# A change to a kernel

A Trainium2 kernel in raw Bass. Each change is traced through the code before it is run; then its result is given, and at the end why.

## The inputs

The reference program's inputs, by name, type and shape:

~~~text
L0_attn_x: float32 [4, 256, 256]
L0_attn_q_w: float32 [256, 256]
L0_attn_kv_w: float32 [128, 256]
L0_attn_c_w: float32 [256, 256]
L0_ffn_router_weight: float32 [8, 256]
L0_ffn_gate_up_proj: float32 [8, 352, 256]
L0_ffn_down_proj: float32 [8, 256, 176]
L0_ffn_sh_gate_w: float32 [704, 256]
L0_ffn_sh_up_w: float32 [704, 256]
L0_ffn_sh_down_w: float32 [256, 704]
L0_ffn_shared_gate_w: float32 [1, 256]
L0_c: float32 [4, 256]
L0_wmod: float32 [256, 1536]
L1_attn_Wq: float32 [256, 256]
L1_attn_Wk: float32 [256, 256]
L1_attn_Wv: float32 [256, 256]
L1_attn_Wo: float32 [256, 256]
L1_ffn_expert_wealth: float32 [8]
L1_ffn_conf_W: float32 [8, 256]
L1_ffn_conf_b: float32 [8]
L1_ffn_base_gate: float32 [256, 896]
L1_ffn_base_up: float32 [256, 896]
L1_ffn_base_down: float32 [896, 256]
L1_ffn_gate_A: float32 [8, 256, 64]
L1_ffn_gate_B: float32 [8, 64, 896]
L1_ffn_up_A: float32 [8, 256, 64]
L1_ffn_up_B: float32 [8, 64, 896]
L1_ffn_down_A: float32 [8, 896, 64]
L1_ffn_down_B: float32 [8, 64, 256]
L1_c: float32 [4, 256]
L1_wmod: float32 [256, 1536]
~~~

## The kernel

This version passes the check below. Parts that the changes do not touch are left out, as marked.

~~~python
from contextlib import ExitStack
import numpy as np
import concourse.bass as bass
from concourse import mybir
F32, F32R, BF16, U32 = mybir.dt.float32, mybir.dt.float32r, mybir.dt.bfloat16, mybir.dt.uint32
ACT = mybir.ActivationFunctionType
ALU = mybir.AluOpType
AX = mybir.AxisListType.X
P = 128
B, S, D = 4, 256, 256
TB = S // P
DC = D // P
NH, HD = 16, 16
NKV = [4, 16]
QK = [(NH + n) * HD for n in NKV]
QKV = [(NH + 2 * n) * HD for n in NKV]
NPART = 6
E = 8
I0, ISH = 176, 704
H0 = E * I0 + ISH
HC0 = -(-H0 // P)
I1, R1 = 896, 64
IC1 = I1 // P
RC1 = E * R1 // P
NMX = NH // 4 + NH // 2
# ... lines 26 to 29 left out
ATT, FFN = 0, 1
PARTS = [(0, 0), (0, 1), (1, 0)]
def rows0(i):
    return min(P, H0 - i * P)
def plan():
    jobs = []
    state = {"ring": list(range(8)), "at": 0}
    def job(kind, *key, n=1, banks=None):
        if banks is None:
            banks = []
            for _ in range(n):
                banks.append(state["ring"][state["at"] % len(state["ring"])])
                state["at"] += 1
        jobs.append((kind, key, banks))
    def ring(banks):
        state["ring"], state["at"] = banks, 0
    def norm(L, half, b):
        job("ln", L, half, b, banks=[])
    def values(L, b):
        for j in range(TB):
            job("v", L, b, j)
    def stack(L, b, j):
        for i in range(2):
            job("stq", L, b, j, i)
        for i in range(-(-NKV[L] // 8)):
            job("stk", L, b, j, i)
    def maxima(L, b, lo, hi):
        for i in range(lo, hi):
            if i < NH // 4:
                job("mx0", L, b, i)
            else:
                job("mx1", L, b, i - NH // 4)
        if hi == NMX:
            job("mp", L, b, banks=[])
# ... lines 64 to 86 stand in the diff
            if (u, first) in ((5, False), (7, True)):
                j = int(first)
                job("qk", L, b + 2, j)
# ... lines 90 to 109 left out
    def attention(L):
        units = NH // 2
        for g in range(B * units + 1):
# ... lines 113 to 125 stand in the diff
            norm(1, ATT, 0)
        if i == 2:
            job("xT", 1, ATT, 0)
# ... lines 129 to 131 left out
        if i == 5:
            values(1, 0)
            norm(1, ATT, 1)
        if i in (6, 7):
# ... lines 136 to 176 stand in the diff
            ring([0, 1, 2, 3, 4, 5])
            job("wT", L, 0)
            job("wT", L, 1)
            for h in range(B // 2):
                for i in range(HC0):
                    n = h * HC0 + i
                    if n + 1 < 2 * HC0:
                        job("w0hi", n + 1, banks=[])
                    job("g", h, i)
                    if n + 1 < 2 * HC0:
# ... lines 187 to 192 stand in the diff
                        for b in (2, 3):
                            if i == 4 * b - 6:
                                norm(L, FFN, b)
# ... lines 196 to 205 left out
                    job("s0", n, banks=[])
                job("dn0", h, HC0 - 2, banks=[6, 7])
                if h == 0:
# ... lines 209 to 225 stand in the diff
            job("base", 0, 0)
            job("wT", L, 0)
            job("base", 0, 1)
# ... lines 229 to 231 left out
            for b in range(B):
                for i in range(IC1):
# ... lines 234 to 244 left out
                        job("hp", b, i, k, banks=[])
                    if i + 2 < IC1:
                        job("base", b, i + 2)
# ... lines 248 to 266 stand in the diff
INPUTS = [
    ("x", (P, B * TB, D), F32), ("cT", (P, 2, DC, B), F32), ("wmod0", (P, DC, 6 * D), F32), ("wmod1", (P, DC, 6 * D), F32),
    ("wqkv0", (P, DC, QKV[0]), F32), ("wo0", (P, DC, D), F32),
# ... lines 270 to 281 left out
def build(nc, dram, out):
# ... lines 283 to 285 left out
    owner, before = {}, {}
    seen = {}
    finished = 0
    for n, (kind, key, banks) in enumerate(jobs):
# ... lines 290 to 296 left out
        if kind in ("da", "dn0"):
# ... lines 298 to 301 left out
        before[n] = {owner[k] for k in banks if k in owner and owner[k] != count_as}
        for k in banks:
            owner[k] = count_as
    with ExitStack() as ctx:
        def sb(name, shape, dt):
            return ctx.enter_context(nc.sbuf_tensor(name, shape, dt))
        def sem(name):
            return ctx.enter_context(nc.semaphore(name))
# ... lines 310 to 314 left out
        modT = sb("modT", [P, 2, 8, B], F32)
# ... lines 316 to 339 left out
        WB = DC * 2 * H0 + HC0 * D
        wreg = sb("expert_weights", [P, WB], F32)
        def carve(region, at, shape, dt=F32):
            n = int(np.prod(shape))
            words = n * (2 if dt == BF16 else 4) // 4
            v = region[:, at:at + words]
            if dt != F32:
                v = v.bitcast(dt)
            names = "abcde"[:len(shape)]
            if len(shape) > 1:
                v = v.rearrange(f"p ({' '.join(names)}) -> p {' '.join(names)}",
                                **dict(zip(names, shape)))
            return v, at + words
        wgu0, at = carve(wreg, 0, (DC, 2, H0))
        wd0, _ = carve(wreg, at, (HC0, D))
        wbase1, at = carve(wreg, 0, (DC, 2, I1))
        wa1, at = carve(wreg, at, (DC, 2, E * R1))
        wb1, at = carve(wreg, at, (RC1, 2, I1))
# ... lines 358 to 361 left out
        wdb1, _ = carve(areg, 0, (RC1, D))
# ... lines 363 to 365 left out
        mT = sb("max_T", [3 * NH, 2, S], BF16)
        AR = 28736
        with nc.sbuf_tensor("arena", [P, AR], F32) as arena:
            pass
        with ExitStack() as first:
            def sb1(name, shape, dt):
                return first.enter_context(nc.sbuf_tensor(name, shape, dt))
# ... lines 373 to 378 left out
        with ExitStack() as second:
            def sb2(name, shape, dt):
                return second.enter_context(nc.sbuf_tensor(name, shape, dt))
# ... lines 382 to 387 left out
        vpad, at = carve(arena, 0, (2, TB, NH, P))
        qk_at = at
        qT, at = carve(arena, at, (2, NH, S), BF16)
        kT, at = carve(arena, at, (2, NH, S), BF16)
        pr_at = at
        pr, at = carve(arena, at, (2, 3 * S))
        qs, at = carve(arena, at, (2, 2 * NH, NPART, HD), BF16)
        qkr, at = carve(arena, at, (2, 2 * NH, HD))
        rot, at = carve(arena, at, (2 * NH, HD))
        rot2, at = carve(arena, at, (2 * NH, HD))
        aT, at = carve(arena, at, (2, DC, S))
        rs, at = carve(arena, at, (S,))
        small["wqkv1"], at = carve(arena, at, (DC, QKV[1]))
        small["wo1"], at = carve(arena, at, (DC, D))
        for name in ("msel", "wsel0"):
            rows, *shape = next(s for n, s, _ in INPUTS if n == name)
            v, at = carve(arena, at, shape, BF16)
            small[name] = v[0:rows]
        assert at <= AR, at
        wmod, at = carve(arena, qk_at, (2, DC, 6 * D))
        modr = [carve(arena, w, (6 * D,))[0] for w in (at, pr_at)]
        kt_at = qk_at + NH * S
        hid0, _ = carve(arena, kt_at + 2 * 2 * D, (2, 2 * S))
        s0, _ = carve(arena, pr_at, (2, 2 * S))
        base, at = carve(arena1, 0, (2, 2, S))
        hw, at = carve(arena1, at, (IC1, S))
        selb, at = carve(arena1, at, (2, RC1, S), BF16)
        wkb, at = carve(arena1, at, (2, S))
        sl1, at = carve(arena1, at, (2, S))
        wda1, at = carve(arena1, at, (IC1, E * R1))
        wd1, at = carve(arena1, at, (IC1, D))
        gu1, _ = carve(arena1, at, (2, 2, S))
        tk, at = carve(arena1, at, (RC1, S))
        xt, _ = carve(arena1, at, (2, 2, S))
        tk1, _ = carve(arena1, at, (RC1, S))
        uw, at = carve(arena1, at, (2, S))
        hk, at = carve(arena1, at, (2, S))
        assert at <= AR1, (at, AR1)
        pt = ctx.enter_context(nc.psum_tensor("psum", [P, 8, 512], F32))
# ... lines 427 to 433 stand in the diff
        vpad_ready, mhalf_ready = sem("vpad_ready"), sem("mhalf_ready")
        roped = sem("roped")
        parts_ready = sem("parts_ready")
        stack_ready = sem("stack_ready")
        max_ready = sem("max_parts_ready")
        diff_ready, sig_ready = sem("diff_ready"), sem("sig_ready")
        z_ready, conf_ready = sem("z_ready"), sem("conf_ready")
        wparts_ready = sem("wparts_ready")
        hthi_ready, htlo_ready = sem("hthi_ready"), sem("htlo_ready")
        w0hi_ready, w0lo_ready = sem("w0hi_ready"), sem("w0lo_ready")
        d0hi_ready, d0lo_ready = sem("d0hi_ready"), sem("d0lo_ready")
        h0hi_ready, h0lo_ready = sem("h0hi_ready"), sem("h0lo_ready")
        silu1 = sem("silu1_ready")
        uw_ready = sem("uw_ready")
# ... lines 448 to 454 stand in the diff
        out_ready, stored = sem("out_ready"), sem("stored")
        dve_step, act_step, pool_step = sem("dve_step"), sem("act_step"), sem("pool_step")
        def after_pe(eng, kind, key):
            eng.wait_ge(pe_jobs, order[kind, key])
        def after(eng, kind, key):
            eng.wait_ge(done[kind], nth[kind, key] + 1)
        def need(eng, *names):
            for n in names:
                eng.wait_ge(loaded[n], 16)
        def chain(eng, s):
            count = [0]
            def link(ins):
                count[0] += 1
                ins.then_inc(s, 1)
                eng.wait_ge(s, count[0])
            return link
        def step_of(L, half, b):
            return (2 * L + half) * B + b
# ... lines 473 to 478 left out
        def slot(L, b):
            return (b + L) % 2
# ... lines 481 to 486 left out
        def _(sp):
            def load(name, dst):
                sp.dma_start(dst, dram[name]).then_inc(loaded[name], 16)
# ... lines 490 to 501 stand in the diff
            load("wd0", wd0)
            for name in ("wqkv1", "wo1", "wr1", "bw", "wsel1"):
                load_small(name)
            after_pe(sp, "dn0", (1, HC0 - 1))
            load("wdb1", wdb1)
            load("wbase1", wbase1)
            load("wa1", wa1)
            load("wb1", wb1)
            after(sp, "op", (1, B - 1))
            load("wda1", wda1)
            load("wd1", wd1)
            for b in range(B):
                sp.wait_ge(out_ready, b + 1)
                sp.dma_start(out.rearrange("b (j p) d -> p (b j) d", p=P)[:, b * TB:(b + 1) * TB, :],
                             x[:, b * TB:(b + 1) * TB, :]).then_inc(stored, 16)
            sp.wait_ge(stored, 16 * B)
        @block.tensor
        def _(pe):
            mm = nc.tensor.matmul
            for n, (kind, key, banks) in enumerate(jobs):
                if not banks:
                    continue
                for k, kk in sorted(before[n]):
                    pe.wait_ge(done[k], nth[k, kk] + 1)
# ... lines 526 to 542 stand in the diff
                    L, b = key
                    need(pe, "identf")
                    pe.wait_ge(gates_ready, L + 1)
                    last = mm(pb, small["identf"][0:B, b:b + 1].broadcast_to((B, P)),
                              gate4[:, L, :, :].rearrange("p g d -> p (g d)"), start=True, stop=True)
                elif kind == "xT":
                    L, half, b = key
                    st = step_of(*key)
                    need(pe, "identf")
                    pe.wait_ge(xn_ready, st + 1)
                    for c in range(DC):
                        for j in range(TB):
                            last = nc.tensor.transpose(pb[:, c * S + j * P:c * S + (j + 1) * P],
                                                       xn[:, st % 2, j, c * P:(c + 1) * P],
                                                       small["identf"][:, :])
                elif kind in ("qk", "v"):
# ... lines 559 to 563 left out
                    for c in range(DC):
                        last = mm(pb[:, 0:hi - lo], hT[:, st % 2, c, j * P:(j + 1) * P],
                                  small[f"wqkv{L}"][:, c, lo:hi], start=c == 0, stop=c == DC - 1)
                elif kind in ("stq", "stk"):
# ... lines 568 to 572 left out
                    for h in range(nh):
                        last = nc.tensor.transpose(
                            ptb[0:NPART * HD, banks[0], h * P:(h + 1) * P],
                            qs[:, tok(L, b, j) % 2, h0 + h, :, :].rearrange("p s d -> p (s d)"),
# ... lines 577 to 587 stand in the diff
                       small["maskQ"][:, :].unsqueeze(1).broadcast_to((P, nh, P)),
                       start=True, stop=False, skip_group_check=True)
                    for q in range(nh):
                        h = i * nh + q
                        last = mm(pb[:, q * nk:(q + 1) * nk],
# ... lines 593 to 595 left out
                elif kind == "mT":
                    L, b = key
                    pe.wait_ge(max_ready, L * B + b + 1)
                    for j in range(TB):
                        last = nc.tensor.transpose(
# ... lines 601 to 683 left out
                elif kind == "dn0":
                    h, i = key
                    n = h * HC0 + i
                    pe.wait_ge(d0lo_ready, n + 1)
                    pe.wait_ge(h0lo_ready, n + 1)
                    for t in range(2 * TB):
                        for a, (w, d) in enumerate(PARTS):
                            last = mm(pt[:, banks[t // TB], t % TB * D:(t % TB + 1) * D],
                                      h0s[0:rows0(i), n % 2, d, t * P:(t + 1) * P], wd0s[0:rows0(i), n % 2, w, :],
                                      start=i == 0 and t % TB == 0 and a == 0,
                                      stop=i == HC0 - 1 and t % TB == TB - 1 and a == len(PARTS) - 1,
                                      skip_group_check=True)
                elif kind == "dn":
# ... lines 697 to 709 stand in the diff
                    need(pe, "wbase1")
                    for g in range(2):
                        for c in range(DC):
                            last = mm(pb[:, g * S:(g + 1) * S], wbase1[:, c, g, i * P:(i + 1) * P],
                                      hT[:, st % 2, c, :], start=c == 0, stop=c == DC - 1)
                elif kind == "sel":
# ... lines 716 to 719 left out
                    for i in range(2):
                        last = mm(pb[:, i * S:(i + 1) * S], small["wsel1"][:, k * RC1 + 2 * q + i, :],
                                  wT[0:2 * E + 6, b % 2, :], start=True, stop=True)
                elif kind == "wk":
                    b, = key
                    for k in range(2):
                        last = mm(pb[:, k * S:(k + 1) * S], small["wsel1"][:, 2 * RC1 + k, :],
                                  wT[0:2 * E + 6, b % 2, :], start=True, stop=True)
                elif kind == "xa":
                    b, c2 = key
                    st = step_of(1, FFN, b)
                    need(pe, "wa1")
                    for g in range(2):
                        for c in range(DC):
                            last = mm(pb[:, g * S:(g + 1) * S], wa1[:, c, g, c2 * P:(c2 + 1) * P],
                                      hT[:, st % 2, c, :], start=c == 0, stop=c == DC - 1)
                elif kind == "lora":
# ... lines 737 to 742 stand in the diff
                        for t, (c, w, h) in enumerate(terms):
                            last = mm(pb[:, g * S:(g + 1) * S], wbs[:, n % 2, w, c, g, :],
# ... lines 745 to 760 left out
        def _(act):
            need(act, "cT")
            for L in range(2):
                nc.scalar.activation(scT[:, L, :, :], small["cT"][:, L, :, :], ACT.Silu).then_inc(silu_ready, 1)
            for kind, key, banks in jobs:
                pb = pt[:, banks[0], :] if banks else None
                def copy_out(dst, src, kind=kind, key=key):
                    nc.scalar.activation(dst, src, ACT.Copy).then_inc(done[kind], 1)
                if kind == "gb":
                    L, b = key
                    after_pe(act, kind, key)
                    if L == 1:
                        after(act, "dn0", (b // 2,))
                    copy_out(gate[:, b, :, :], pb.rearrange("p (g d) -> p g d", g=2))
# ... lines 775 to 781 stand in the diff
                        if half2 == ATT:
                            after_pe(act, "v", (L2, b2, TB - 1))
# ... lines 784 to 788 left out
                    for c in range(DC):
                        ins = nc.scalar.activation(hT[:, st % 2, c, :], pb[:, c * S:(c + 1) * S], ACT.Identity,
                                                   bias=modT[:, L, 4 * half + c, b:b + 1],
                                                   scale=modT[:, L, 4 * half + 2 + c, b:b + 1])
                    ins.then_inc(done[kind], 1)
# ... lines 794 to 819 left out
                elif kind == "stq":
                    L, b, j, i = key
                    after_pe(act, kind, key)
                    if b >= 2 and j == 0 and i == 0:
# ... lines 824 to 829 stand in the diff
                    if b >= 2:
                        after_pe(act, "T", (L, b - 2, NH // 2 - 1))
                    copy_out(mT[:, slot(L, b), :], ptb[0:3 * NH, banks[0], 0:S])
                elif kind == "T":
# ... lines 834 to 841 left out
                    nc.scalar.activation(pr[:, n % 2, :], src, ACT.Exp, scale=SCALE).then_inc(done[kind], 1)
# ... lines 843 to 957 left out
        def _(dve):
            link = chain(dve, dve_step)
            vec = nc.vector
            def layer_stats(st):
                b = st % B
                if st:
                    dve.wait_ge(stats_ready, st)
                for j in range(TB):
                    ins = vec.bn_stats(stats[:, j, :], x[:, b * TB + j, :])
                link(ins)
                for j in range(TB):
                    ins = vec.bn_aggr(mv[:, st % 8, j, :], stats[:, j, :])
                ins.then_inc(stats_ready, 1)
            def residual(kind, L, half, b, bank, last=True):
                after(dve, "gb", (L, b))
                ins = vec.tensor_tensor(tmp[:, :, :], pt[:, bank, :].rearrange("p (j d) -> p j d", j=TB),
                                        gate[:, b, half, :].unsqueeze(1).broadcast_to((P, TB, D)), ALU.mult)
                if last:
                    ins.then_inc(done[kind], 1)
                    dve.wait_ge(done[kind], nth[kind, (b // 2,) if kind == "dn0" else (L, b)] + 1)
                else:
                    link(ins)
                xb = x[:, b * TB:(b + 1) * TB, :]
                ins = vec.tensor_tensor(xb, xb, tmp[:, :, :], ALU.add)
                if L == 1 and half == FFN:
                    ins.then_inc(out_ready, 1)
                    return
                link(ins)
                layer_stats(step_of(L, half, b) + B)
            def bf16_parts(src, rest, dst):
                link(vec.tensor_copy(dst(0), src))
# ... lines 989 to 1017 stand in the diff
                    dve.wait_ge(rstd_ready, st + 1)
                    if st >= 2:
                        q = st - 2
                        after_pe(dve, "xT", (q // (2 * B), q // B % 2, q % B))
                    for j in range(TB):
                        ins = vec.tensor_scalar(xn[:, st % 2, j, :], x[:, b * TB + j, :],
                                                mv[:, st % 8, j, 0:1], rstd[:, st % 8, j:j + 1],
                                                ALU.subtract, ALU.mult)
                    ins.then_inc(xn_ready, 1)
                elif kind == "rope":
# ... lines 1028 to 1041 left out
                    vec.tensor_tensor(o2[:, :, hh:HD], r[:, :, 0:hh], sn[:, :, hh:HD], ALU.mult).then_inc(roped, 1)
# ... lines 1043 to 1049 left out
                    link(vec.tensor_copy(st_[:, 0:nh, 0, :], o))
                    link(vec.tensor_tensor(o2, o, st_[:, 0:nh, 0, :], ALU.subtract))
                    link(vec.tensor_copy(st_[:, 0:nh, 1, :], o2))
# ... lines 1053 to 1067 stand in the diff
                    nh = 512 // (P * (j + 1))
                    after_pe(dve, kind, key)
                    vec.tensor_reduce(mx[:, slot(L, b), j, i * nh:(i + 1) * nh], pb.rearrange("p (h k) -> p h k", h=nh),
                                      AX, ALU.max).then_inc(done[kind], 1)
                elif kind == "mp":
# ... lines 1073 to 1076 left out
                    bf16_parts(mx[:, slot(L, b), :, :], mrest[:, :, :],
                               lambda s: mparts[:, slot(L, b), :, s, :]).then_inc(max_ready, 1)
# ... lines 1079 to 1156 left out
                elif kind == "hs0":
                    h, = key
                    for b in (2 * h, 2 * h + 1):
                        dve.wait_ge(hthi_ready, b + 1)
                        half = slice(b % 2 * S, (b % 2 + 1) * S)
# ... lines 1162 to 1175 stand in the diff
                    nr = rows0(i)
                    after(dve, "g", key)
# ... lines 1178 to 1180 left out
                    vec.tensor_tensor(hid0[0:nr, n % 2, :], s0[0:nr, n % 2, :], pb[0:nr, :],
                                      ALU.mult).then_inc(done[kind], 1)
                elif kind == "wb":
                    h, i = key
                    nr = rows0(i)
# ... lines 1186 to 1188 left out
                    vec.tensor_tensor(hid, hid, pb[0:nr, :], ALU.mult).then_inc(done[kind], 1)
                elif kind == "s0":
# ... lines 1191 to 1199 stand in the diff
                                      h0s[0:nr, n % 2, 0, :].bitcast(F32), ALU.subtract).then_inc(h0lo_ready, 1)
# ... lines 1201 to 1210 stand in the diff
                    after_pe(dve, kind, key)
                    if c == 0:
                        after(dve, "sel", (b, 1, RC1 // 2 - 1))
                        if b > 0:
                            dve.wait_ge(tsum_ready, b)
# ... lines 1216 to 1230 stand in the diff
                    dve.wait_ge(wbhi_ready, n + 1)
                    vec.tensor_tensor(wbs[:, n % 2, 1, :, :, :], wb1[:, :, :, i * P:(i + 1) * P],
                                      wbs[:, n % 2, 0, :, :, :].bitcast(F32), ALU.subtract).then_inc(wblo_ready, 1)
                elif kind == "wdlo":
                    n, = key
                    dve.wait_ge(wdhi_ready, n + 1)
                    vec.tensor_tensor(wds[:, n % 2, 1, :], wda1[:, n % IC1, :],
                                      wds[:, n % 2, 0, :].bitcast(F32), ALU.subtract).then_inc(wdlo_ready, 1)
# ... lines 1239 to 1265 left out
                elif kind == "da" and key[1] == IC1 - 1:
# ... lines 1267 to 1276 left out
                    ins.then_inc(done[kind], 1)
                    dve.wait_ge(done[kind], b + 1)
                    vec.tensor_tensor(tk[:, :, :], tk[:, :, :], tk1[:, :, :], ALU.add).then_inc(tsum_ready, 1)
        @block.gpsimd
        def _(pool):
            link = chain(pool, pool_step)
            gp = nc.gpsimd
            gp.memset(mhalf[:, :], -0.5).then_inc(mhalf_ready, 1)
            pool.wait_ge(mhalf_ready, 1)
            def inverse_std(st):
# ... lines 1287 to 1294 stand in the diff
                for q in range(slots.start, slots.stop):
                    for r in range(TB):
                        v = vpad[:, q, r, :, :]
                        ones = bass.AP(v.tensor, v.offset + P // 2, [v.ap[0], [4 * P, NH // 4], [P + HD, 4], [1, HD]])
                        ins = gp.memset(ones, 1.0)
                ins.then_inc(vpad_ready, 1)
            pad(slice(0, 2), 1)
            for kind, key, banks in jobs:
                if kind == "rope":
# ... lines 1304 to 1311 left out
                    k4 = s[:, NH:nh, :, :].rearrange("p h (a c) d -> p h a c d", c=2)
                    gp.tensor_copy(k4[:, :, 1:3, 1, :], k4[:, :, 0:1, 0, :].broadcast_to((P, nh - NH, 2, HD)))
                    gp.tensor_copy(s[:, NH:nh, 2, :], s[:, NH:nh, 1, :]).then_inc(stack_ready, 1)
# ... lines 1315 to 1325 stand in the diff
                    after(pool, kind, key)
                    after(pool, "wk", (b,))
# ... lines 1328 to 1333 stand in the diff
                    if i == 0 and b > 0:
                        after_pe(pool, "dn", (1, b - 1))
                    gp.tensor_tensor(hw[:, i, :], hk[:, 0, :], hk[:, 1, :], ALU.add).then_inc(hw_ready, 1)
# ... lines 1337 to 1345 left out
    rope = np.zeros((2, S, 2, HD), np.float32)
    for L, f in enumerate((f0, f1)):
# ... lines 1348 to 1380 left out
    for L in range(2):
        o[f"wmod{L}"] = kmajor(a[f"L{L}_wmod"])
    kv = a["L0_attn_kv_w"]
    half = kv.shape[0] // 2
# ... lines 1385 to 1411 left out
    arrays, dram = {}, {}
# ... lines 1413 to 1416 left out
        dram[name] = nc.dram_tensor("in_" + name, list(shape), dt, kind="ExternalInput").ap()
# ... lines 1418 to 1421 left out
~~~

## The check

Each version is built for the chip and then run in the instruction-level simulator with its race detector on. The run must end, and the outputs must be finite and agree with the reference within bounds. A version can fail by a data race, a semaphore race, a deadlock, NaN or inf, wrong values, a read of memory that it has not written, or a refusal by the build. The simulator fills memory that was never written with NaN and refuses most reads of bytes that still belong to an earlier tile. The race detector takes semaphore waits and drains, with what follows from them, as order. Queue order serves between TensorE's matmuls and transposes, except in the row-tile case below; on another engine it does not order a compute instruction's write after an earlier compute instruction's read, whatever the distance. It also counts as data races, when nothing orders them, two engines on one PSUM bank and 32-partition quadrant, reads included; two matmuls from different row tiles of one tiling mode into one bank and quadrant; and two Pool instructions in which different Q7 cores both read or both write the same 16 partitions, the cores being counted from each operand's start partition. A wait on an engine's compute instruction covers its earlier compute instructions. Most reads of SBUF or PSUM bytes last written under another tensor's name are refused, padding included.

## Change 1, to the kernel above

~~~diff
--- before.py
+++ after.py
@@ -64,23 +64,24 @@
     def beside(L, b, u, first):
         nk = -(-NKV[L] // 8)
         if b + 1 < B:
-            stacks = [[("stq", 0, 0)], [("stq", 0, 1)], [("stk", 0, i) for i in range(nk)],
-                      [("stq", 1, 0)], [("stq", 1, 1)], [("stk", 1, i) for i in range(nk)]]
-            if u < 3:
-                for kind, j, i in stacks[2 * u + 1 - first]:
+            steps = [[("stq", 0, 0)], [("stq", 0, 1)],
+                     [("stk", 0, i) for i in range(nk)], [("stq", 1, 0)],
+                     [("stq", 1, 1), 0], [("stk", 1, i) for i in range(nk)],
+                     [1, 2], [3], [4, 5], [6], [7, 8], [9], [10, 11], [], ["mT"], []]
+            for step in steps[2 * u + 1 - first]:
+                if step == "mT":
+                    job("mT", L, b + 1)
+                elif isinstance(step, int):
+                    maxima(L, b + 1, step, step + 1)
+                else:
+                    kind, j, i = step
                     job(kind, L, b + 1, j, i)
-            elif u < 7:
-                lo = 3 * (u - 3)
-                if first:
-                    maxima(L, b + 1, lo, lo + 2)
-                else:
-                    maxima(L, b + 1, lo + 2, lo + 3)
-            elif not first:
-                job("mT", L, b + 1)
             if b > 0 and (u, first) == (0, False):
                 values(L, b + 1)
         if b + 2 < B:
             if (u, first) == (2, True):
+                if L == 0:
+                    job("st", b + 2, banks=[])
                 norm(L, ATT, b + 2)
             if (u, first) == (4, False):
                 job("xT", L, ATT, b + 2)
@@ -113,13 +114,13 @@
             b, u = g // units, g % units
             if b < B:
                 job("T", L, b, u, banks=[u % 2, u % 2 + 1])
-                if u == 1 and b > 0:
-                    job("op", L, b - 1)
                 beside(L, b, u, True)
             if g:
                 b2, u2 = (g - 1) // units, (g - 1) % units
                 job("pv", L, b2, u2, banks=[3 + u2 // 2 % 2])
             if b < B:
+                if u == 1 and b > 0:
+                    job("op", L, b - 1)
                 beside(L, b, u, False)
     def before_attention(i):
         if i == 1:
@@ -136,41 +137,43 @@
             stack(1, 0, i - 6)
         if i == 7:
             job("xT", 1, ATT, 1)
-        if 8 <= i <= 11:
-            maxima(1, 0, 3 * (i - 8), 3 * (i - 7))
-        if i in (12, 13):
-            job("qk", 1, 1, i - 12)
-            job("rope", 1, 1, i - 12, banks=[])
+        if 7 <= i <= 12:
+            maxima(1, 0, 2 * (i - 7), 2 * (i - 6))
         if i == 14:
             job("mT", 1, 0)
+        if i in (13, 15):
+            job("qk", 1, 1, (i - 13) // 2)
+            job("rope", 1, 1, (i - 13) // 2, banks=[])
+    job("st", 0, banks=[])
+    norm(0, ATT, 0)
+    job("mod", 0, 0)
+    job("mt", 0, 0)
+    job("xT", 0, ATT, 0)
+    for j in range(TB):
+        job("qk", 0, 0, j)
+        job("rope", 0, 0, j, banks=[])
+    values(0, 0)
+    job("st", 1, banks=[])
+    norm(0, ATT, 1)
+    job("mod", 0, 1)
+    job("mod", 0, 2)
+    job("xT", 0, ATT, 1)
+    for j in range(TB):
+        stack(0, 0, j)
+        job("qk", 0, 1, j)
+    job("mt", 0, 1)
     for i in range(3):
-        job("mod", 0, i)
-    job("mt", 0)
+        maxima(0, 0, 4 * i, 4 * i + 4)
+        job("mod", 1, i)
+    values(0, 1)
+    for half in range(2):
+        job("mt", 1, half)
+    for b in range(B):
+        job("gb", 0, b)
+    job("mT", 0, 0)
+    for j in range(TB):
+        job("rope", 0, 1, j, banks=[])
     for L in range(2):
-        ring(list(range(8)))
-        if L == 0:
-            norm(L, ATT, 0)
-            job("xT", L, ATT, 0)
-            for j in range(TB):
-                job("qk", L, 0, j)
-                job("rope", L, 0, j, banks=[])
-            values(L, 0)
-            for b in range(B):
-                job("gb", L, b)
-            norm(L, ATT, 1)
-            job("xT", L, ATT, 1)
-            for i in range(3):
-                job("mod", 1, i)
-            job("mt", 1)
-            for j in range(TB):
-                stack(L, 0, j)
-            for j in range(TB):
-                job("qk", L, 1, j)
-            maxima(L, 0, 0, NMX)
-            values(L, 1)
-            job("mT", L, 0)
-            for j in range(TB):
-                job("rope", L, 1, j, banks=[])
         ring([5, 6, 7])
         attention(L)
         if L == 0:
@@ -187,6 +190,8 @@
                         job("w0lo", n + 1, banks=[])
                     job("u", h, i)
                     job("wb", h, i)
+                    if n in (HC0, HC0 + 1):
+                        job("res", n - HC0, banks=[])
                     if n == 0:
                         job("op", L, B - 1)
                     if h == 0:
@@ -209,17 +214,19 @@
                     job("wT", L, 2)
                     job("wT", L, 3)
                 job("dn0", h, HC0 - 1, banks=[6, 7])
+            for b in (2, 3):
+                job("res", b, banks=[])
             job("rezero", banks=[])
         else:
             def inputs(b):
                 for k in range(2):
                     for q in range(RC1 // 2):
                         job("sel", b, k, q)
-                if b == 0:
-                    job("op", L, B - 1)
                 for c in range(RC1):
                     job("xa", b, c)
                 job("wk", b)
+                if b == 0:
+                    job("op", L, B - 1)
             def item(n):
                 return n // 2 // IC1, n // 2 % IC1, n % 2
             ring([5, 6, 7, 4])
@@ -248,19 +255,19 @@
                     if i > 0:
                         job("da", b, i - 1, banks=[0, 1, 2, 3])
                     if b < B - 1:
-                        if i == 1:
+                        if i == 0:
                             norm(L, FFN, b + 1)
+                        if i == 2:
+                            job("xT", L, FFN, b + 1)
                         if i == 3:
-                            job("xT", L, FFN, b + 1)
-                        if i == 5:
                             job("rt", L, b + 1)
                 job("hs", b, IC1 - 1, 1, banks=[])
                 if b < B - 1:
                     job("base", b + 1, 0)
-                    job("base", b + 1, 1)
                     job("wT", L, b + 1)
                 job("da", b, IC1 - 1, banks=[0, 1, 2, 3])
                 if b < B - 1:
+                    job("base", b + 1, 1)
                     inputs(b + 1)
                 job("dn", L, b)
     return jobs
@@ -427,7 +434,9 @@
         ptb = pt[:, :, :].bitcast(BF16)
         pe_jobs = sem("pe_jobs")
         done = {k: sem("done_" + k) for k in seen}
-        loaded = {n: sem("ld_" + n) for n, _, _ in INPUTS}
+        pieces = [f"wmod{L}_{i}" for L in range(2) for i in range(3)] + [f"x_{b}" for b in range(B)]
+        loaded = {n: sem("ld_" + n) for n in [n for n, _, _ in INPUTS] + pieces
+                  if n not in ("x", "wmod0", "wmod1")}
         silu_ready = sem("silu_ready")
         gates_ready = sem("gates_ready")
         stats_ready, rstd_ready, xn_ready = sem("stats_ready"), sem("rstd_ready"), sem("xn_ready")
@@ -448,7 +457,7 @@
         h_ready = sem("h_ready")
         hw_ready = sem("hw_ready")
         tsum_ready = sem("tsum_ready")
-        xt_ready, xhi_ready = sem("xt_ready"), sem("xhi_ready")
+        xt_ready, xhi_ready, xlo1_ready = sem("xt_ready"), sem("xhi_ready"), sem("xlo1_ready")
         wbhi_ready, wblo_ready = sem("wbhi_ready"), sem("wblo_ready")
         wdhi_ready, wdlo_ready = sem("wdhi_ready"), sem("wdlo_ready")
         hhi_ready, hlo_ready = sem("hhi_ready"), sem("hlo_ready")
@@ -490,12 +499,23 @@
             def load_small(name):
                 t = small[name]
                 load(name, t[tuple(slice(None) for _ in t.shape)])
+            def load_wmod(L, i):
+                columns = slice(i * 512, (i + 1) * 512)
+                sp.dma_start(wmod[:, L, :, columns], dram[f"wmod{L}"][:, :, columns])\
+                    .then_inc(loaded[f"wmod{L}_{i}"], 16)
             load_small("cT")
-            load("wmod0", wmod[:, 0, :, :])
-            sp.dma_start(x[:, :, :], dram["x"]).then_inc(loaded["x"], 16)
-            for name in ("identf", "wqkv0", "rope", "identb"):
-                load_small(name)
-            load("wmod1", wmod[:, 1, :, :])
+            for b in range(B):
+                sp.dma_start(x[:, b * TB:(b + 1) * TB, :], dram["x"][:, b * TB:(b + 1) * TB, :])\
+                    .then_inc(loaded[f"x_{b}"], 16)
+                if b == 0:
+                    load_wmod(0, 0)
+                    for name in ("identf", "wqkv0", "rope"):
+                        load_small(name)
+            for i in (1, 2):
+                load_wmod(0, i)
+            load_small("identb")
+            for i in range(3):
+                load_wmod(1, i)
             for name in ("maskQ", "msel", "maskT", "wo0", "wr0", "iota", "wsel0"):
                 load_small(name)
             load("wgu0", wgu0)
@@ -526,17 +546,16 @@
                 pb = pt[:, banks[0], :]
                 if kind == "mod":
                     L, i = key
-                    if i == 0:
-                        pe.wait_ge(silu_ready, L + 1)
-                        need(pe, f"wmod{L}")
+                    pe.wait_ge(silu_ready, L + 1)
+                    need(pe, f"wmod{L}_{i}")
                     for c in range(DC):
                         last = mm(pb[0:B, :], scT[:, L, c, :], wmod[:, L, c, i * 512:(i + 1) * 512],
                                   start=c == 0, stop=c == DC - 1)
                 elif kind == "mt":
-                    L, = key
+                    L, half = key
                     need(pe, "identf")
-                    after(pe, "mod", (L, 2))
-                    for q, col in enumerate((0, 128, 256, 384, 768, 896, 1024, 1152)):
+                    after(pe, "mod", (L, 2 * half))
+                    for q, col in enumerate(range(3 * D * half, 3 * D * half + 4 * P, P)):
                         last = nc.tensor.transpose(pb[:, q * B:(q + 1) * B], modr[L][0:B, col:col + P],
                                                    small["identf"][0:B, 0:B])
                 elif kind == "gb":
@@ -577,11 +596,11 @@
                             small["identb"][:, :])
                 elif kind in ("mx0", "mx1"):
                     L, b, i = key
-                    if kind == "mx0" and i == 0:
+                    j = 0 if kind == "mx0" else 1
+                    if i == 0:
                         need(pe, "maskQ")
-                        after(pe, "stq", (L, b, TB - 1, 1))
-                        after(pe, "stk", (L, b, TB - 1, -(-NKV[L] // 8) - 1))
-                    j = 0 if kind == "mx0" else 1
+                        after(pe, "stq", (L, b, j, 1))
+                        after(pe, "stk", (L, b, j, -(-NKV[L] // 8) - 1))
                     nk = P * (j + 1)
                     nh = 512 // nk
                     mm(pb.rearrange("p (h k) -> p h k", h=nh)[:, :, j * P:nk], small["identb"][:, :],
@@ -697,13 +716,15 @@
                     L, b = key
                     need(pe, "wd1", "wdb1")
                     pe.wait_ge(hw_ready, (b + 1) * IC1)
+                    for j in range(TB):
+                        for i in range(IC1):
+                            mm(pb[:, j * D:(j + 1) * D], hw[:, i, j * P:(j + 1) * P], wd1[:, i, :],
+                               start=j == 0 and i == 0, stop=False, skip_group_check=True)
                     pe.wait_ge(tsum_ready, b + 1)
-                    terms = [(hw[:, i, :], wd1[:, i, :]) for i in range(IC1)]
-                    terms += [(tk[:, c, :], wdb1[:, c, :]) for c in range(RC1)]
                     for j in range(TB):
-                        for i, (h, w) in enumerate(terms):
-                            last = mm(pb[:, j * D:(j + 1) * D], h[:, j * P:(j + 1) * P], w,
-                                      start=i == 0, stop=i == len(terms) - 1)
+                        for c in range(RC1):
+                            last = mm(pb[:, j * D:(j + 1) * D], tk[:, c, j * P:(j + 1) * P], wdb1[:, c, :],
+                                      start=False, stop=j == TB - 1 and c == RC1 - 1, skip_group_check=True)
                 elif kind == "base":
                     b, i = key
                     st = step_of(1, FFN, b)
@@ -737,6 +758,7 @@
                     b, i, k = key
                     n = chunk(b, i)
                     after(pe, "xa", (b, RC1 - 1))
+                    pe.wait_ge(xlo1_ready, (b + 1) * RC1)
                     pe.wait_ge(wblo_ready, n + 1)
                     for g in range(2):
                         terms = [(c, w, h) for c in range(RC1) for w, h in PARTS]
@@ -775,7 +797,7 @@
                 elif kind == "xT":
                     L, half, b = key
                     st = step_of(*key)
-                    after(act, "mt", (L,))
+                    after(act, "mt", (L, half))
                     after_pe(act, kind, key)
                     if st >= 2:
                         L2, half2, b2 = (st - 2) // (2 * B), (st - 2) // B % 2, (st - 2) % B
@@ -824,6 +846,12 @@
                         after_pe(act, "T", (L, b - 2, NH // 2 - 1))
                     copy_out(qT[0:NPART * HD, slot(L, b), 8 * i:8 * i + 8, j * P:(j + 1) * P],
                              ptb[0:NPART * HD, banks[0], :].rearrange("p (h q) -> p h q", h=8))
+                elif kind == "stk":
+                    L, b, j, i = key
+                    n = min(8, NKV[L])
+                    after_pe(act, kind, key)
+                    copy_out(kT[0:NPART * HD, slot(L, b), 8 * i:8 * i + n, j * P:(j + 1) * P],
+                             ptb[0:NPART * HD, banks[0], 0:n * P].rearrange("p (h q) -> p h q", h=n))
                 elif kind == "mT":
                     L, b = key
                     after_pe(act, kind, key)
@@ -989,29 +1017,28 @@
                 link(vec.tensor_tensor(rest, src, dst(0), ALU.subtract))
                 link(vec.tensor_copy(dst(1), rest))
                 return vec.tensor_tensor(dst(2), rest, dst(1), ALU.subtract)
-            need(dve, "x")
-            for b in range(B):
-                layer_stats(b)
             for kind, key, banks in jobs:
                 pb = pt[:, banks[0], :] if banks else None
-                if kind == "mod":
+                if kind == "st":
+                    need(dve, f"x_{key[0]}")
+                    layer_stats(key[0])
+                elif kind == "mod":
                     L, i = key
                     after_pe(dve, kind, key)
                     vec.tensor_copy(modr[L][0:B, i * 512:(i + 1) * 512], pb[0:B, :]).then_inc(done[kind], 1)
-                    if i == 2:
-                        after(dve, kind, key)
+                elif kind == "mt":
+                    L, half = key
+                    after_pe(dve, kind, key)
+                    m = modT[:, L, 4 * half:4 * half + 4, :]
+                    link(vec.tensor_copy(m, pb[:, 0:4 * B].rearrange("p (q b) -> p q b", q=4)))
+                    vec.tensor_scalar(m[:, 2:4, :], m[:, 2:4, :], 1.0, None, ALU.add).then_inc(done[kind], 1)
+                    if half:
                         g = modr[L][0:B, :].rearrange("p (g k d) -> p g k d", g=2, k=3)[:, :, 2, :]
                         a, s = tmp[0:B, :, :], gate4[:, L, :, :]
                         link(vec.scalar_tensor_tensor(a, g, -1.0, g, ALU.mult, ALU.max))
                         vec.tensor_scalar(s, g, 0.0, 2.0, ALU.is_ge, ALU.mult)
                         link(vec.tensor_scalar(a, a, 0.25, None, ALU.max))
                         vec.scalar_tensor_tensor(s, s, -1.0, a, ALU.add, ALU.mult).then_inc(gates_ready, 1)
-                elif kind == "mt":
-                    L, = key
-                    after_pe(dve, kind, key)
-                    link(vec.tensor_copy(modT[:, L, :, :], pb[:, 0:8 * B].rearrange("p (q b) -> p q b", q=8)))
-                    m = modT[:, L, :, :].rearrange("p (g k c) b -> p g k (c b)", g=2, k=2)[:, :, 1, :]
-                    vec.tensor_scalar(m, m, 1.0, None, ALU.add).then_inc(done[kind], 1)
                 elif kind == "ln":
                     L, half, b = key
                     st = step_of(*key)
@@ -1053,15 +1080,6 @@
                     vec.tensor_tensor(st_[:, 0:NH, 5, :], o2[:, 0:NH, :], st_[:, 0:NH, 1, :], ALU.subtract)
                     vec.tensor_tensor(st_[:, NH:nh, 4, :], o2[:, NH:nh, :], st_[:, NH:nh, 1, :],
                                       ALU.subtract).then_inc(parts_ready, 1)
-                elif kind == "stk":
-                    L, b, j, i = key
-                    n = min(8, NKV[L])
-                    after_pe(dve, kind, key)
-                    if b >= 2 and j == 0 and i == 0:
-                        after_pe(dve, "T", (L, b - 2, NH // 2 - 1))
-                    vec.tensor_copy(kT[0:NPART * HD, slot(L, b), 8 * i:8 * i + n, j * P:(j + 1) * P],
-                                    ptb[0:NPART * HD, banks[0], 0:n * P].rearrange("p (h q) -> p h q", h=n))\
-                       .then_inc(done[kind], 1)
                 elif kind in ("mx0", "mx1"):
                     L, b, i = key
                     j = 0 if kind == "mx0" else 1
@@ -1162,14 +1180,6 @@
                         ins = vec.tensor_tensor(hTs[:, 1, :, half], hT[:, b % 2, :, :],
                                                 hTs[:, 0, :, half].bitcast(F32), ALU.subtract)
                     ins.then_inc(htlo_ready, 1)
-                elif kind == "w0lo":
-                    n, = key
-                    i = n % HC0
-                    nr = rows0(i)
-                    dve.wait_ge(w0hi_ready, n + 1)
-                    vec.tensor_tensor(wgs[:, n % 2, 1, :, :, 0:nr], wgu0[:, :, :, i * P:i * P + nr],
-                                      wgs[:, n % 2, 0, :, :, 0:nr].bitcast(F32), ALU.subtract)\
-                       .then_inc(w0lo_ready, 1)
                 elif kind == "u":
                     h, i = key
                     n = h * HC0 + i
@@ -1191,9 +1201,6 @@
                     n, = key
                     i = n % HC0
                     nr = rows0(i)
-                    dve.wait_ge(d0hi_ready, n + 1)
-                    vec.tensor_tensor(wd0s[0:nr, n % 2, 1, :], wd0[0:nr, i, :],
-                                      wd0s[0:nr, n % 2, 0, :].bitcast(F32), ALU.subtract).then_inc(d0lo_ready, 1)
                     dve.wait_ge(h0hi_ready, n + 1)
                     after(dve, "wb", key0(n))
                     vec.tensor_tensor(h0s[0:nr, n % 2, 1, :], hid0[0:nr, n % 2, :],
@@ -1201,10 +1208,10 @@
                 elif kind == "dn":
                     after_pe(dve, kind, key)
                     residual(kind, key[0], FFN, key[1], banks[0])
-                elif kind == "dn0" and key[1] == HC0 - 1:
-                    after_pe(dve, kind, key)
-                    for q in range(2):
-                        residual(kind, 0, FFN, 2 * key[0] + q, banks[q], last=q == 1)
+                elif kind == "res":
+                    b, = key
+                    after_pe(dve, "dn0", (b // 2, HC0 - 1))
+                    residual("dn0", 0, FFN, b, 6 + b % 2, last=b % 2 == 1)
                 elif kind == "xa":
                     b, c = key
                     n = b * RC1 + c
@@ -1216,15 +1223,15 @@
                     if n:
                         after(dve, kind, ((n - 1) // RC1, (n - 1) % RC1))
                     for k in range(2):
+                        if n and k == 1:
+                            dve.wait_ge(xlo1_ready, n)
                         ins = vec.tensor_tensor(xt[:, k, :, :], pb.rearrange("p (g s) -> p g s", g=2),
                                                 selb[:, k, c:c + 1, :].broadcast_to((P, 2, S)), ALU.mult)
                         ins.then_inc(xt_ready, 1)
-                    for k in range(2):
-                        dve.wait_ge(xt_ready, 2 * n + k + 1)
-                        dve.wait_ge(xhi_ready, 2 * n + k + 1)
-                        ins = vec.tensor_tensor(xam[:, k, 1, c, :, :], xt[:, k, :, :],
-                                                xam[:, k, 0, c, :, :].bitcast(F32), ALU.subtract)
-                    ins.then_inc(done[kind], 1)
+                    dve.wait_ge(xt_ready, 2 * n + 1)
+                    dve.wait_ge(xhi_ready, 2 * n + 1)
+                    vec.tensor_tensor(xam[:, 0, 1, c, :, :], xt[:, 0, :, :],
+                                      xam[:, 0, 0, c, :, :].bitcast(F32), ALU.subtract).then_inc(done[kind], 1)
                 elif kind == "wblo":
                     n, = key
                     i = n % IC1
@@ -1287,8 +1294,7 @@
                 pool.wait_ge(stats_ready, st + 1)
                 link(gp.tensor_scalar(ve[:, st % 8, :], mv[:, st % 8, :, 1], EPS, None, ALU.add))
                 gp.tensor_tensor(rstd[:, st % 8, :], ve[:, st % 8, :], mhalf[:, :], ALU.pow).then_inc(rstd_ready, 1)
-            for b in range(B):
-                inverse_std(b)
+            inverse_std(0)
             def pad(slots, count):
                 gp.memset(vpad[:, slots, :, :, :], 0.0).then_inc(vpad_ready, 1)
                 pool.wait_ge(vpad_ready, count)
@@ -1315,11 +1321,27 @@
                 elif kind == "rezero":
                     after_pe(pool, "dn0", (1, HC0 - 1))
                     pad(slice(0, 1), 3)
+                elif kind == "st" and key[0]:
+                    inverse_std(key[0])
                 elif kind == "op":
                     inverse_std(step_of(*key[:1], ATT, key[1]) + B)
-                elif kind == "dn0" and key[1] == HC0 - 1:
-                    for b in (2 * key[0], 2 * key[0] + 1):
-                        inverse_std(step_of(0, FFN, b) + B)
+                elif kind == "res":
+                    inverse_std(step_of(0, FFN, key[0]) + B)
+                elif kind == "w0lo":
+                    n, = key
+                    i = n % HC0
+                    nr = rows0(i)
+                    pool.wait_ge(w0hi_ready, n + 1)
+                    gp.tensor_tensor(wgs[:, n % 2, 1, :, :, 0:nr], wgu0[:, :, :, i * P:i * P + nr],
+                                     wgs[:, n % 2, 0, :, :, 0:nr].bitcast(F32), ALU.subtract)\
+                      .then_inc(w0lo_ready, 1)
+                elif kind == "s0":
+                    n, = key
+                    i = n % HC0
+                    nr = rows0(i)
+                    pool.wait_ge(d0hi_ready, n + 1)
+                    gp.tensor_tensor(wd0s[0:nr, n % 2, 1, :], wd0[0:nr, i, :],
+                                     wd0s[0:nr, n % 2, 0, :].bitcast(F32), ALU.subtract).then_inc(d0lo_ready, 1)
                 elif kind == "lora":
                     b, i, k = key
                     m = 2 * chunk(b, i) + k
@@ -1328,6 +1350,12 @@
                     if m >= 2:
                         pool.wait_ge(h_ready, m - 1)
                     gp.tensor_tensor(uw[:, k, :], gu1[:, m % 2, 1, :], wkb[:, k, :], ALU.mult).then_inc(uw_ready, 1)
+                elif kind == "xa":
+                    b, c = key
+                    n = b * RC1 + c
+                    pool.wait_ge(xhi_ready, 2 * n + 2)
+                    gp.tensor_tensor(xam[:, 1, 1, c, :, :], xt[:, 1, :, :],
+                                     xam[:, 1, 0, c, :, :].bitcast(F32), ALU.subtract).then_inc(xlo1_ready, 1)
                 elif kind == "hp" and key[2] == 1:
                     b, i, _ = key
                     pool.wait_ge(h_ready, 2 * chunk(b, i) + 2)
~~~

### Trace

1. Hunks in order.
- `beside`: 16 steps of stq/stk/mx/mT, and a new job `st` for b+2 in layer 0.
- `attention`: `op` moves behind `pv`.
- Prologue: stacks of (0,0) now come before `mod 1,*`; `mt` splits into halves; ring 0..7 is kept.
- FFN0: `res` jobs replace the DVE/Pool work of the last `dn0`. Layer 1: `op`, `base`, `xT`, `ln` move.
- Semaphores: the `loaded` pieces `wmodL_i` and `x_b`, plus `xlo1_ready`.
- SP: loads cut into pieces.
- PE: `mod`, `mt`, `mx` waits, `dn` split into two passes, `lora` wait.
- ACT: `xT` waits on the half; `stk` arrives from DVE.
- DVE: `st`, `mod`, `mt`, `res`, `xa` change; `stk`, `w0lo` and the wd0s part of `s0` leave.
- Pool: `inverse_std` per job; `w0lo`, `s0` and `xa` parts arrive.

2. `beside` indices. `2 * u + 1 - first` gives 0 for (0,True), 8 for (4,True), 15 for (7,False), and the list has 16 entries. NMX = 4 + 8 = 12, and indices 0..11 each occur once. Index 11 gives hi = 12, so `mp` follows at entry 12 and `mT` at entry 14. First mx0 is at entry 4, behind stk j=0 at entry 2. First mx1 is at entry 8, behind stk j=1 at entry 5. Waits `after(pe, "stq", (L, b, j, 1))` and the stk one match those halves. Closed.

3. `stk` on ACT. Does losing `after_pe(dve, "T", (L, b - 2, NH // 2 - 1))` expose kT? ACT's stq branch carries `if b >= 2 and j == 0 and i == 0:` with the same T wait, and stq(L,b,0,0) precedes stk(L,b,0,0) in ACT's stream. Slot reuse in attention closes there. The source is bank reads of bf16 by ACT, which the Trainium skill's PSUM page allows at element alignment; the destination is SBUF.

4. The prologue now runs stacks before `mod 1,*`. What bytes do they share? In the arena, relative to `qk_at`: qT is (2,16,256) BF16 = 8192 elements = 4096 words, so words 0..4095. kT is 4096..8191. `wmod` is carved at `qk_at` with (2,2,1536) F32 = 6144 words, so words 0..6143. wmod L=0 holds 0..3071; wmod L=1, c=0 holds 3072..4607; L=1, c=1 holds 4608..6143.

5. qT slot 0 is words 0..2047, inside wmod0. The mods of layer 0 all precede stq(0,0,0,0) in PE's list, and ACT's `after_pe(act, kind, key)` on stq covers these reads. Their loads were waited for by `need(pe, f"wmod{L}_{i}")`. Closed for qT.

6. kT slot: `slot(0,0)` = 0, n = min(8, 4) = 4 heads. Head h, column half j is at words 4096 + 128h + 64j, 64 long. With h = 0..3 and j = 0,1 this fills 4096..4607. In wmod L=1, c=0 that is column 4096 − 3072 = 1024 up to 1535: exactly piece `wmod1_2`, on partitions 0..95. So `copy_out(kT[0:NPART * HD, slot(L, b), ...` writes bytes that `load_wmod(1, 2)` fills and `mod (1, 2)` reads.

7. Does anything order these? Old order: `for i in range(3): job("mod", 1, i)` came before `stack(L, 0, j)`, so stk's wait on PE implied the wmod1 load and reads were over. New order: stack(0,0,0) and stack(0,0,1) precede `mod 1,0..2`. On PE, the work before stk(0,0,0,0) needs cT through silu, wmod0 pieces, identf, wqkv0 and the stack inputs; `need(pe, "wmod1_2")` comes only in mod(1,2), the third trip of the later loop. The SP queue issues wmod1 after identb, and the Trainium skill's DMA page says only the completion semaphore orders a DMA's data. ACT's new branch waits only on PE and the bank.

8. Could an omitted line supply the wait? Lines carried over unchanged cannot name `loaded["wmod1_2"]`, since that name is new, and the old `wmod1` is removed from `loaded`. A wait on done["mod"] for layer 1 ahead of stk would hang, as PE reaches those mods only after maxima(0,0,0,4), which needs stk done. Hence DMA write and ACT write of words 4096..4607 are unordered. Even if the load lands early, stk overwrites Wmod1 before mod(1,2) reads it; if late, it overwrites kT. Data race on every schedule.

9. `st` jobs. `layer_stats(st)` waits `stats_ready >= st` and adds 1, all on DVE. Prologue: st 0 and 1, count 2. Attention 0, b=0, u=2: st 2, count 3. At b=1, u=1, `job("op", L, b - 1)` = op(0,0) comes; st 3 is emitted only at b=1, u=2. The DVE branch of op is left out, but `residual` ends in `layer_stats(step_of(L, half, b) + B)` = layer_stats(4), which waits for 4 with the count at 3. Were op to use `residual`, as Pool's `inverse_std(step_of(...ATT...) + B)` indicates, DVE would stall on itself. This lies well after the prologue.

10. `mt`: half 0 takes columns 0..511 and needs mod piece 0; half 1 takes 768..1279 and needs pieces 1 and 2, waited for by `2 * half`. The gate tail reads modr up to column 1535; DVE's wait on PE's mt(L,1) follows PE's wait on mod done (L,2). Closed.

11. `dn`: `start` only at j=0,i=0 clears the bank; for j=1 its columns 256..511 have clear bits and overwrite, then accumulate. By the PSUM page of the Trainium skill this is the sound idiom. Closed.

12. `xa`: Pool reads xt[:,1] after `xhi_ready >= 2n+2`; DVE rewrites k=1 only after `xlo1_ready >= n`; lora waits `(b + 1) * RC1`. All operands of Pool's instruction are SBUF. `w0lo` and `s0` on Pool likewise touch SBUF only, and wait for their hi parts. `res` for b%2 = 0 uses bank 6 with link, then b%2 = 1 uses bank 7 and increments done; Pool's steps 8+b run in order.

13. Ranking. The kT / wmod1 piece 2 overlap comes in the prologue, before any attention work, and is certain. The stats_ready stall of step 9 would come at batch 1 of attention 0, later, and rests partly on an omitted branch. The forecast is a data race on arena words 4096..4607 between the wmod1_2 load and ACT's stk copy.

Verdict before the run: it fails with a data race (chance of passing: 3 in 100).

### Result

The version failed with a data race.

~~~text
RaceCondition: Single-core race (core 0)
WRITE(arena) without proper synchronization with prior op WRITE(arena) that updates ld_wmod1_2 to 16, but this WRITE only waited on ld_wmod1_2 >= 0. The prior op is SDMA packets on HWDGE queue of SP (qSPDynamicHW) engines 0,1,2,3,4,5,6,7,8,9,10,11,12,13,14,15 (#14 on engine 0).
Prior Instruction I-66 :  SP DMACopy out=[dt.float32@arena_set+12288:[[28736, 128], [1536, 2], [1, 512]]] in=[dt.float32@in_wmod1_set+1024:[[1536, 256], [1, 1], [1, 512]]] queue=qSPDynamicHW mode=Copy oob_is_err=True cce_op=AluOpType.bypass single_packet=False ant_dge_precooked=False  update:S[ld_wmod1_2]+=16
Current Instruction I-6803 : ACT Activation wait:S[pe_jobs]>=13 out=[dt.bfloat16@arena_set+24576:[[57472, 96], [256, 4], [1, 128]]] in=[dt.bfloat16@psum_set+4096:[[8192, 96], [1, 512]], 0, 1, 0] func=ActivationFunctionType.Copy  update:S[done_stk]++1
~~~

## Trying a fix

Steps 6 to 8 found it: I-66 is load `wmod1_2`, and I-6803, waiting only on `pe_jobs` >= 13, is `stk` (0, 0, 0, 0). All layer 1 `mod` jobs must precede the stacks. Step 9's wait on `stats_ready` likewise needs `st` 3 before `op` (0, 0).

~~~diff
--- before.py
+++ after.py
@@ -80,7 +80,7 @@
                 values(L, b + 1)
         if b + 2 < B:
+            if L == 0 and (u, first) == (0, True):
+                job("st", b + 2, banks=[])
             if (u, first) == (2, True):
-                if L == 0:
-                    job("st", b + 2, banks=[])
                 norm(L, ATT, b + 2)
             if (u, first) == (4, False):
@@ -159,14 +159,14 @@
     job("mod", 0, 2)
     job("xT", 0, ATT, 1)
+    for i in range(3):
+        job("mod", 1, i)
     for j in range(TB):
         stack(0, 0, j)
         job("qk", 0, 1, j)
     job("mt", 0, 1)
-    for i in range(3):
-        maxima(0, 0, 4 * i, 4 * i + 4)
-        job("mod", 1, i)
-    values(0, 1)
     for half in range(2):
         job("mt", 1, half)
+    maxima(0, 0, 0, NMX)
+    values(0, 1)
     for b in range(B):
         job("gb", 0, b)
~~~

The `pe_jobs` wait of `stk` now covers the `wmod1` loads and reads. With `mt` (1, 1) before the maxima, `max_ready` also orders the gate reads of `modr[1]` before `pr` is written. `mt` (0, 1) still precedes it, so `gates_ready` keeps its order, and `stats_ready` reaches 4 before `op` (0, 0). The moved `res`, Pool and layer 1 jobs meet waits in left-out branches and could still fail. Chance of passing: 66 in 100.

The patched version passed the check.

The patched version passed the check and was not run on a chip. It cures the overlap, but gives up placing the stacks ahead of layer 1's `mod` jobs and spreading those among the maxima. "All layer 1 `mod` jobs must precede" is too wide: only piece 2 shares words with the kT copies of `stack(0, 0, j)`, so for them only `mod` (1, 2) has to come first. The `st` hunk rests on the left-out DVE `op` branch; no run tested it alone. That `max_ready` orders the gate reads before `pr` is written rests also on the waits of ACT's `T` branch, which are left out.

## Why change 1 failed

The deciding rule, which comes from the DMA page of the Trainium skill, is that a DMA's completion semaphore orders its data; here `stk` had no wait that led back to the one of load `wmod1_2`. Before the change the layer 1 mods stood ahead of `stack(L, 0, j)` on PE, so the PE wait of `stk` covered both the load and its reads. A chip would be harmed too: by the code, stk overwrites weights that mod (1, 2) has yet to read, or the load overwrites kT.

The trace in hindsight. The forecast of a data race was right. Steps 6 to 8 decided it, and they hold except for the words "and the bank" in step 7: ACT's printed `stk` branch waits on PE alone, and the waits for a bank's earlier users stand on PE. Step 10 checked the gate reads of `modr` against their writers only, not against `pr`, which is carved from the words of `modr[1]`.

Step 9's second fault was never reached, since the race stopped the first version and the patched version carries the `st` hunk. Before op (0, 0) only st 0, 1 and 2 have been counted, so `stats_ready` is 3, while `layer_stats(4)` would wait for 4. The DVE `op` branch is left out, so the stall is likely, not shown; Pool's printed `inverse_std` for that job waits for 5. The patched version puts st 3 before op (0, 0).

To carry over. When jobs are reordered over a region that carves loaded weights and later buffers from the same words, compute both word ranges. Where they meet, check that every writer of the later buffer there is still ordered, by its own wait or through the waits of other engines, after the load and after the last read of the loaded data.
